# A change to a kernel

A Trainium2 kernel in Tile. Each change is traced through the code before it is run; then its result is given, and at the end why.

## The inputs

From the reference program:

~~~python
kernel_name = 'mk_conv_seq_d2_conv_nchw256_7e3a4a'
~~~

The reference program's inputs, by name, type and shape:

~~~text
x: float32 [2, 256, 64, 64]
L0_conv_mask: float32 [2, 1, 32, 32]
L0_conv_Wq: float32 [256, 256]
L0_conv_bq: float32 [256]
L0_conv_Wk: float32 [256, 256]
L0_conv_bk: float32 [256]
L0_conv_Wv: float32 [256, 256]
L0_conv_bv: float32 [256]
L0_conv_Wf: float32 [256, 512]
L0_conv_bf: float32 [256]
L1_conv_qkv_w: float32 [256, 768]
L1_conv_qkv_b: float32 [768]
L1_conv_out_w: float32 [256, 256]
L1_conv_out_b: float32 [256]
L1_conv_ca_w1: float32 [256, 64]
L1_conv_ca_b1: float32 [64]
L1_conv_ca_w2: float32 [64, 256]
L1_conv_ca_b2: float32 [256]
L1_conv_sa_w1: float32 [64, 4, 7, 7]
L1_conv_sa_b1: float32 [64]
L1_conv_bn1_g: float32 [64]
L1_conv_bn1_b: float32 [64]
L1_conv_bn1_m: float32 [64]
L1_conv_bn1_v: float32 [64]
L1_conv_sa_w2: float32 [256, 1, 7, 7]
L1_conv_sa_b2: float32 [256]
L1_conv_bn2_g: float32 [256]
L1_conv_bn2_b: float32 [256]
L1_conv_bn2_m: float32 [256]
L1_conv_bn2_v: float32 [256]
~~~

## The kernel

This version passes the check below. Parts that the changes do not touch are left out, as marked.

~~~python
import math
from collections import deque
from contextlib import ExitStack
import concourse.bass as bass
import concourse.tile as tile
from concourse import mybir
from concourse.masks import make_identity
from concourse._compat import with_exitstack
F32 = mybir.dt.float32
I32 = mybir.dt.int32
AF = mybir.ActivationFunctionType
ALU = mybir.AluOpType
AX = mybir.AxisListType
PSUM = bass.MemoryType.PSUM
B, C, H, W = 2, 256, 64, 64
N = H * W
P = 128
KC = C // P
CH = 512
NCHUNK = N // CH
HEADS0, HD0 = 8, 32
NPAIR = HEADS0 // 2
HG = 4
NMB = N // P
PB = 4
NPIECE = NMB // PB
AHEAD = 2
EB = 8
DN = 8
EARLY = 9
HEADS1, HD1 = 4, 64
WS = 8
NW = W // WS
CR = 64
KS, PAD = 7, 3
WP = W + 2 * PAD
RB = 30
BLOCKS = ((0, 0, 24), (17, 24, 40), (34, 40, 64))
HALVES = (slice(0, 64), slice(64, 128))
NG = C // 4
UG = 4
UQ = UG // 4
NU = NG // UG
UW = UG * KS
EPS = 1e-5
ROOM = 4 * len(BLOCKS) * UG * WP
SCALE0 = 1.0 / math.sqrt(HD0)
SAFE = 60.0
@with_exitstack
def conv_seq_kernel(ctx: ExitStack, tc: tile.TileContext, a, out):
    nc = tc.nc
    const = ctx.enter_context(tc.tile_pool(name="const", bufs=1))
    dram = ctx.enter_context(tc.tile_pool(name="dram", bufs=1, space=bass.MemoryType.DRAM))
    psum = ctx.enter_context(ExitStack())
    ps = {}
    def psum_layout(name, pairs, ones):
        psum.close()
        for k, n in (("pair", pairs), ("one", ones)):
            ps[k] = psum.enter_context(
                tc.tile_pool(name=f"ps{name}{k}", bufs=n, space=PSUM)
            )
    def psum2(name):
        return ps["pair"].tile([P, 2, CH], F32, tag="s", name=name)
    def psum1(name):
        return ps["one"].tile([P, CH], F32, tag="h", name=name)
    psum_layout("0", 3, 2)
    ident = const.tile([P, P], F32, name="ident")
    make_identity(nc, ident)
    ones = const.tile([P, P], F32, name="ones")
    nc.gpsimd.memset(ones, 1.0)
    headsum = const.tile([P, 32], F32, name="headsum")
# ... lines 72 to 74 left out
    keysum = const.tile([P, HEADS0, 4, HEADS0], F32, name="keysum")
# ... lines 76 to 78 left out
    foldsum = const.tile([P, 3, 4, HEADS0], F32, name="foldsum")
# ... lines 80 to 85 left out
    xo = const.tile([P, KC, WS, WP], F32, name="xo")
    nc.gpsimd.memset(xo, 0.0)
    cbias1 = const.tile([P, NU], F32, name="cbias1")
    q_s = {
        (b, c): dram.tile([P, KC * CH], F32, name=f"qs_{b}_{c}")
# ... lines 91 to 93 left out
    inv_s = {
        (b, c): dram.tile([HG, KC, 4, P], F32, name=f"invs_{b}_{c}")
# ... lines 96 to 98 left out
    mask_s = dram.tile([B, NCHUNK, CH], F32, name="masks")
    x_s = dram.tile([B, len(BLOCKS), P, NG, WP], F32, name="xs")
    w_s = dram.tile([NU, P, 2 * 32 * UW], F32, name="ws")
    k_s, v_s = (
        {
            (b, g, p): dram.tile([P, PB * P], F32, name=f"{n}s_{b}_{g}_{p}")
# ... lines 105 to 111 left out
    def weight(name, shape, src):
        t = const.tile(shape, F32, name=name)
        pending.append((t, src))
        return t
    wf = weight("WfT", [P, 2 * KC, C], a["WfT"].rearrange("(k p) o -> p k o", p=P))
# ... lines 117 to 124 left out
    cb1 = const.tile([P, 1], F32, name="ca_b1")
    cw2 = const.tile([P, C], F32, name="ca_w2")
    for h in range(2):
        pending.append((cb1[64 * h : 64 * h + 64], a["ca_b1"]))
        pending.append((cw2[64 * h : 64 * h + 64], a["ca_w2"]))
    zero_s = dram.tile([P, 2 * 32 * UW], F32, name="zeros")
    r1_s = dram.tile([32 + 4, NU, UW], F32, name="r1s")
    r2_s = dram.tile([32 + 4, NU, 4, UW // 4], F32, name="r2s")
    def prepare(mk, cwp):
        h2 = H // 2
        m3s, mhs = [], []
        for b in range(B):
            m3 = mk.tile([h2, 3, h2 + 2], F32, tag="m3", name=f"m3_{b}")
# ... lines 138 to 144 left out
            nc.gpsimd.dma_start(m3[h2 - 1 : h2, 2, 1 : h2 + 1], a["mask"][b][h2 - 1 : h2, :])
            m3s.append(m3)
        rows = 32 + 4
        bn1 = cwp.tile([rows, NG, 5], F32, name="bn1")
# ... lines 149 to 151 left out
        raw1 = cwp.tile([rows, NG, KS], F32, name="raw1")
        src = a["sa_w1"].rearrange("(h g) k (y x) -> h k y g x", h=2, y=KS)
        for q in range(4):
            nc.gpsimd.dma_start(raw1[KS * q : KS * q + KS], src[q % 2, q // 2])
        yield
        bj = cwp.tile([P, NU, 5], F32, name="bj")
        src = a["bn1"].rearrange("(u j) s o -> j u (s o)", j=4)
        for j in range(4):
            nc.gpsimd.dma_start(bj[32 * j : 32 * j + 32], src[j].partition_broadcast(32))
        bn2 = cwp.tile([rows, 2, 16, 10], F32, name="bn2")
        nc.gpsimd.memset(bn2, 1.0)
        src = a["bn2"].rearrange("(h q j) s k -> h j q (s k)", h=2, j=4)
        for j in range(4):
            for h in range(2):
                nc.gpsimd.dma_start(
                    bn2[KS * j : KS * j + KS, h], src[h, j].partition_broadcast(KS)
                )
                nc.gpsimd.dma_start(bn2[32 + j : 33 + j, h], src[h : h + 1, j])
        yield
        raw2 = cwp.tile([rows, 16, 4, KS], F32, name="raw2")
        src = a["sa_w2"].rearrange("(h q j) k (y x) -> h k j y q x", h=2, j=4, y=KS)
        for i in range(4):
            for j in range(4):
                nc.gpsimd.dma_start(
                    raw2[KS * j : KS * j + KS, :, i, :], src[i % 2, i // 2, j]
                )
        m1 = cwp.tile([rows, NG, KS], F32, name="m1")
        nc.gpsimd.memset(m1, 0.0)
        m2 = cwp.tile([rows, NU, 4, UQ, KS], F32, name="m2")
        nc.gpsimd.memset(m2, 0.0)
        zero = cwp.tile([P, 2 * 32 * UW], F32, name="zero")
# ... lines 183 to 191 left out
        for b, m3 in enumerate(m3s):
            nc.vector.tensor_copy(m3[:, :, 0:1], m3[:, :, 1:2])
            nc.vector.tensor_copy(m3[:, :, h2 + 1 : h2 + 2], m3[:, :, h2 : h2 + 1])
            mid = mk.tile([h2, h2 + 2], F32, tag="mid", name=f"mid_{b}")
            nc.vector.tensor_scalar_mul(mid, m3[:, 1], 0.75)
            mv = mk.tile([h2, 2, h2 + 2], F32, tag="mv", name=f"mv_{b}")
            mh = mk.tile([h2, 2, h2, 2], F32, tag="mh", name=f"mh_{b}")
# ... lines 199 to 202 left out
            m75 = mk.tile([h2, 2, h2], F32, tag="m75", name=f"m75_{b}")
# ... lines 204 to 229 left out
        ):
            g, beta, mean, var, cbias = (t[:, :, i] for i in range(5))
            sc, sh = (cwp.tile(list(g.shape), F32, name=name + i) for i in ("_sc", "_sh"))
            nc.vector.tensor_scalar_add(sc, var, EPS)
            norms.append((g, beta, mean, cbias, sc, sh))
        for n in norms:
            nc.scalar.activation(n[4], n[4], AF.Sqrt)
# ... lines 237 to 257 left out
        for i in range(4):
            h, k = i % 2, i // 2
            v = sc2.rearrange("p (h q) k -> p h q k", h=2)[:, h, :, k]
            nc.vector.tensor_mul(
                m2[0:nd, :, i],
                raw2[0:nd, :, i, :].rearrange("p (u q) x -> p u q x", q=UQ),
                v[0:nd].rearrange("p (u q) -> p u q", q=UQ).unsqueeze(3).to_broadcast(
                    [nd, NU, UQ, KS]
                ),
            )
# ... lines 268 to 278 left out
    def spread(row, n):
        f = row.shape[-1]
        return row.rearrange("p u f -> u p f").to_broadcast([NU, n, f])
    def bands():
        band1 = w_s.rearrange("u p (m f) -> u (p m) f", f=UW)
        band2 = w_s.rearrange("u p (m f) -> u (p m) f", f=UW // 4)
        for u in range(NU):
            nc.sync.dma_start(w_s[u], zero_s)
            yield
# ... lines 288 to 310 left out
    nm = const.tile([P, B * NCHUNK // 4], F32, name="nm")
    flag = const.tile([1, 1], I32, name="flag")
    warm = const.tile([1, 1], F32, name="warm")
    with (
        tc.tile_pool(name="mk", bufs=2) as mk,
        tc.tile_pool(name="w0", bufs=1) as w0,
        tc.tile_pool(name="st0", bufs=2) as st0,
        tc.tile_pool(name="x0", bufs=1) as x0,
        tc.tile_pool(name="cw", bufs=1) as cwp,
        tc.manual_schedule(),
    ):
        idle = w0.tile([P, CH], F32, name="idle")
# ... lines 323 to 327 left out
        for n in ("WqT", "WkT", "WvT"):
            t = w0.tile([P, KC, C], F32, name=n)
            src = a[n].rearrange("(k p) o -> p k o", p=P)
            for kc in range(KC if n == "WqT" else 1):
                ks = slice(kc, kc + 1) if n == "WqT" else slice(0, KC)
                nc.scalar.dma_start(t[:, ks], src[:, ks])
            wqk.append(t)
        wq, wk, wv = wqk
        bias = {}
        for n in ("bq", "bk"):
            t = w0.tile([P, KC], F32, name=n)
            src = a[n].rearrange("h d (g k) -> k (h d) g", g=KC)
            for k in range(2):
                nc.scalar.dma_start(t[64 * k : 64 * k + 64, :], src[k])
            bias[n] = t
        chunks = [(b, c) for b in range(B) for c in range(NCHUNK)]
        xs0 = []
        def load_chunk():
            if len(xs0) == len(chunks):
                return
            b, c = chunks[len(xs0)]
            x = x0.tile([P, KC, CH], F32, name=f"x0_{b}_{c}")
            src = a["x"][b].rearrange("(k p) h w -> p k (h w)", p=P)
            for kc in range(1 if xs0 else KC):
                ks = slice(0, KC) if xs0 else slice(kc, kc + 1)
                nc.sync.dma_start(x[:, ks], src[:, ks, c * CH : (c + 1) * CH])
            xs0.append(x)
        def norms(i, tops):
            s = psum1(f"nrm_{i}")
            for n in range(2 * KC):
                s_ = s[32 * n : 32 * n + 32, 0 : CH // 4]
                nc.tensor.matmul(
                    s_, headsum, tops[:, n].rearrange("p c n -> p (c n)"), start=True, stop=True
                )
            nc.vector.tensor_reduce(nm[:, i : i + 1], s[:, 0 : CH // 4], AX.X, ALU.max)
        prepared = prepare(mk, cwp)
        next(prepared)
        for _ in range(3):
            load_chunk()
        last = None
        for i, (b, c) in enumerate(chunks):
            load_chunk()
            x = xs0[i]
            sq = st0.tile([P, 2 * KC, CH], F32, tag="sq", name=f"sq_{b}_{c}")
            if i % 4 == 0:
                tops = st0.tile([P, 2 * KC, 4, CH // 16], F32, tag="top16", name=f"top16_{i}")
            for n, w in (("q", wq), ("k", wk)):
# ... lines 375 to 389 left out
                t = st0.tile([P, KC, CH], F32, tag=n, name=f"{n}st_{b}_{c}", bufs=3)
# ... lines 391 to 403 left out
            )
            if i > 4 and i % 4 == 2:
                norms(i // 4 - 1, last)
            if i % 4 == 3:
                last = tops
            for t, src in pending[4 * i : 4 * i + 4]:
                nc.scalar.dma_start(t, src)
            if i % 2 == 0:
                next(prepared, None)
        row = psum1("toprow")
        top = w0.tile([P, 1], F32, name="top")
        for i, (b, c) in enumerate(chunks):
# ... lines 416 to 429 left out
            for copy, ms in evict:
                v = st0.tile([P, KC, 4, P], F32, tag="v", name=f"vst_{b}_{c}_{ms.start}", bufs=3)
# ... lines 432 to 443 left out
            elif i == 4:
                nc.tensor.matmul(row[0:1, 0:P], top, ident, start=True, stop=True)
                qk2 = w0.tile([1, 2], F32, name="qk2")
# ... lines 447 to 449 left out
                prod = w0.tile([1, 1], F32, name="prod")
                nc.vector.tensor_mul(prod, qk2[:, 0:1], qk2[:, 1:2])
                nc.vector.tensor_scalar(flag, prod, (SAFE / SCALE0) ** 2, None, ALU.is_le)
            elif i == 6:
                s = psum1("bvf")
                for oc in range(KC):
# ... lines 456 to 463 left out
                nc.vector.tensor_add(bf, s[:, 0:KC], bf)
            next(prepared, None)
            if i == len(chunks) - 4:
                for _ in prepared:
                    pass
                nc.scalar.activation(warm, ones[0:1, 0:1], AF.Exp)
    psum.close()
    def by_columns(out, weights, x, start, stop):
        for o in range(0, weights.shape[-1], 32):
            nc.tensor.matmul(
                out[o : o + 32], weights[:, o : o + 32], x, start=start, stop=stop
            )
    def pipeline(arm, shifted, pools):
        fp, xpool, gp, wp, avp, ctx_conv = pools
        cpool = ctx_conv.enter_context(tc.tile_pool(name=f"conv{arm}", bufs=1))
        ep = ctx_conv.enter_context(tc.tile_pool(name=f"e{arm}", bufs=EB))
        att = ExitStack()
        kvp = att.enter_context(tc.tile_pool(name=f"kv{arm}", bufs=AHEAD + 1))
        qp = att.enter_context(tc.tile_pool(name=f"q{arm}", bufs=2))
        psum_layout(f"att{arm}", 2, 3)
        slots = [
            (b, c, g, m)
            for b in range(B)
            for c in range(NCHUNK)
            for g in range(KC)
            for m in range(NMB)
# ... lines 490 to 492 left out
        now = [0]
        later = deque()
        stages = deque()
        def at(delay, action):
            later.append((now[0] + delay, action))
        def load_piece(n):
            if n * PB >= len(slots):
                return
            b, c, g, m = slots[n * PB]
            p = m // PB
            nm_ = f"{arm}_{b}_{c}_{g}_{p}"
            k = kvp.tile([P, PB * P], F32, tag="k", name=f"k{nm_}")
            nc.sync.dma_start(k, k_s[b, g, p])
            v = kvp.tile([P, PB, P], F32, tag="v", name=f"v{nm_}")
            nc.sync.dma_start(v, v_s[b, g, p].rearrange("p (m d) -> p m d", m=PB))
            kts[b, c, g, p], vts[b, c, g, p] = k, v
        def load_q(b, c):
            q = qp.tile([P, KC, CH], F32, tag="q", name=f"q{arm}_{b}_{c}")
            nc.sync.dma_start(q, q_s[b, c].rearrange("p (g n) -> p g n", g=KC))
            qts[b, c] = q
        def load_x(b, c):
            x = xpool.tile([P, KC, CH], F32, tag="x", name=f"x{arm}_{b}_{c}")
            src = a["x"][b].rearrange("(k p) h w -> p k (h w)", p=P)
            nc.sync.dma_start(x, src[:, :, c * CH : (c + 1) * CH])
            xts[b, c] = x
            mc = gp.tile([P, CH], F32, tag="mc", name=f"mc{arm}_{b}_{c}")
            nc.sync.dma_start(mc, mask_s[b, c].partition_broadcast(P))
            mts[b, c] = mc
        def row_max(b, c, g):
            q = qts[b, c]
            mx = gp.tile([P, 4, HG, NCHUNK], F32, tag="mx", name=f"mx{arm}_{b}_{c}_{g}")
            for p in range(NPIECE):
                k = kvp.tile([P, PB * P], F32, tag="k", name=f"kx{arm}_{b}_{c}_{g}_{p}")
# ... lines 526 to 542 left out
            neg = gp.tile([P, 4, HG], F32, tag="neg", name=f"neg{arm}_{b}_{c}_{g}")
            nc.vector.tensor_reduce(neg, mx, AX.X, ALU.max, negate=True)
            rows = gp.tile([P, CH], F32, tag="rows", name=f"rows{arm}_{b}_{c}_{g}")
# ... lines 546 to 557 left out
            return rows
        shift = [None]
        def scores(i):
            b, c, g, m = slots[i]
            if shifted and m == 0:
                shift[0] = row_max(b, c, g)
            k, q = kts[b, c, g, m // PB], qts[b, c]
# ... lines 565 to 582 left out
            e = es[i] = ep.tile([P, HG, CH], F32, tag="e", name=f"e{arm}_{i}")
            def exp(tile, h):
                nc.scalar.activation(e[:, h, :], tile, AF.Exp, scale=SCALE0)
# ... lines 586 to 588 left out
        def fold(total, b, c, g):
            if g == 0:
                t = cpool.tile([P, 2 * 32 * UW], F32, tag="w0", name=f"fold{arm}_{b}_{c}")
# ... lines 592 to 602 left out
        def products(i):
            b, c, g, m = slots[i]
            chains = 1 if (b, c) == (B - 1, NCHUNK - 1) else 2
            folded = (b, c) < (B - 1, NCHUNK - 2)
            if m == 0:
                acc[0] = avp.tile([P, CH], F32, tag="av", name=f"av{arm}_{i}")
                acc[1] = ep.tile([P, HG, CH], F32, tag="sum", name=f"sum{arm}_{i}", bufs=3)
                totals[b, c, g] = acc[1]
                if chains == 2:
                    room = cpool.tile([P, ROOM], F32, tag="room", name=f"odd{arm}_{i}")
# ... lines 613 to 622 left out
            else:
                total = acc[1 + m % chains]
                nc.vector.tensor_add(total, first.pop(m % chains, total), e)
            if stop and chains == 2:
                nc.vector.tensor_add(acc[1], acc[1], acc[2])
            if stop:
                if g == 0:
                    fts[b, c] = fp.tile([P, KC, CH], F32, tag="f", name=f"f{arm}_{b}_{c}")
                f = fts[b, c]
                nc.scalar.copy(f[:, g, :], av)
                if folded:
                    fold(totals.pop((b, c, g)), b, c, g)
                if g == 0:
                    return
                both = [] if folded else [totals.pop((b, c, gg)) for gg in range(KC)]
                parts = folds.pop((b, c), [])
                inv = fp.tile([P, P], F32, tag="inv", name=f"inv{arm}_{i}")
                rd = fp.tile([P, KC, 4, P], F32, tag="rd", name=f"rd{arm}_{i}")
                def denominators():
                    s = psum2(f"dn{arm}_{i}")
                    terms = [
                        (keysum[:, h].rearrange("p i h -> p (i h)"), both[h // HG][:, h % HG, :])
                        for h in range(HEADS0 if both else 0)
                    ]
                    terms += [(foldsum[:, n], part) for n, part in enumerate(parts)]
                    for n, (weights, x) in enumerate(terms):
                        for q in range(4):
                            r = slice(32 * q, 32 * q + 32)
                            nc.tensor.matmul(
                                s[r, 0, 0:P],
                                weights,
                                x[:, q * P : (q + 1) * P],
                                start=(n == 0),
                                stop=(n == len(terms) - 1),
                            )
                    nc.scalar.copy(inv, s[:, 0, 0:P])
                def store_inv(engines):
                    for q in range(4):
                        engines[q % len(engines)].dma_start(
                            inv_s[b, c][:, :, q].rearrange("h g n -> g h n"),
                            inv[32 * q : 32 * q + HEADS0],
                        )
                def spread(engines):
                    for h in range(HG):
                        engines[h % len(engines)].dma_start(
                            rd[32 * h : 32 * h + 32].rearrange("p g q n -> p (g q n)"),
                            inv_s[b, c][h].rearrange("g q n -> (g q n)").partition_broadcast(32),
                        )
                late = EB + 1 if (b, c) == (0, 0) else 0
                wait = DN + 2 * folded
                at(wait, denominators)
                at(wait + 1, lambda: nc.vector.reciprocal(inv, inv))
                queues = (nc.gpsimd,)
                if (b, c) == (B - 1, NCHUNK - 1):
                    queues = (nc.sync, nc.gpsimd)
                at(wait + 1, lambda: store_inv(queues))
                at(wait + 1, lambda: spread(queues))
                at(wait + 7 + late, lambda: nc.vector.tensor_mul(f, f, rd.rearrange("p g q n -> p g (q n)")))
        def stage(b, c):
            x, f = xts.pop((b, c)), fts.pop((b, c))
            tag = f"{arm}_{b}_{c}"
            mc = mts.pop((b, c))
            s = psum2(f"hy{tag}")
            t = gp.tile([P, KC, CH], F32, tag="t", name=f"t{tag}")
            x1 = gp.tile([P, KC, CH], F32, tag="x1", name=f"x1{tag}")
            xw = [x[:, kc, :].rearrange("p (r w c) -> p w r c", r=WS, w=NW) for kc in range(KC)]
            for half in range(2):
                for oc in range(KC):
                    for kc in range(KC * half, KC * half + KC):
                        by_columns(
                            s[:, oc, :],
                            wf[:, kc, oc * P : (oc + 1) * P],
                            f[:, kc - KC, :] if half else xw[kc],
                            start=(kc == 0),
                            stop=(kc == 2 * KC - 1),
                        )
            for oc in range(KC):
                nc.scalar.activation(
                    t[:, oc, :], s[:, oc, :], AF.Identity, bias=bf[:, oc : oc + 1]
                )
            for oc in range(KC):
# ... lines 704 to 726 left out
            gt = gp.tile([P, half], F32, tag="g", name=f"g{tag}")
# ... lines 728 to 740 left out
            t = gp.tile([P, KC, CH], F32, tag="t", name=f"sg{tag}")
# ... lines 742 to 749 left out
            u = wp.tile([P, KC, CH], F32, tag="u", name=f"u{tag}")
# ... lines 751 to 769 left out
            def project_out(hc, s):
                qk = wp.tile([P, 2, CH], F32, tag=f"qk{hc}", name=f"qk{tag}_{hc}")
                for j in range(2):
                    n = KC * j + hc
                    nc.scalar.activation(
                        qk[:, j, :],
                        s[:, j, :],
                        AF.Identity,
                        bias=bqkv[:, n : n + 1],
                        scale=0.5 * HD1**-0.5 if j == 0 else 0.5,
                    )
                qks.append(qk)
            project_out(0, project(0))
            yield True
# ... lines 784 to 790 left out
                            r = slice(64 * h, 64 * h + 64)
                            p = 64 * ((w + t) % 2)
                            tok = slice(t * P + 64 * w, t * P + 64 * w + 64)
                            at0 = 64 * (4 * hc + t)
                            nc.tensor.matmul(
                                s[p : p + 64, h, at0 : at0 + 64],
                                qk[r, 0, tok],
                                qk[r, 1, tok],
                                start=True,
                                stop=True,
                            )
            e = wp.tile([P, 16, 64], F32, tag="ew", name=f"ew{tag}")
            nc.scalar.copy(e.rearrange("p (h n) k -> p h (n k)", h=2), s)
            mx = gp.tile([P, 16], F32, tag="mxw", name=f"mxw{tag}")
            nc.vector.tensor_reduce(mx, e, AX.X, ALU.max)
            nc.vector.tensor_sub(e, e, mx.unsqueeze(2).to_broadcast([P, 16, 64]))
            yield True
            v = wp.tile([P, 4, C], F32, tag="vw", name=f"vw{tag}")
            s = psum2(f"vw{tag}")
            sv = s.rearrange("p a (t o) -> p (a t) o", t=2)
            for t in range(4):
                for kc in range(KC):
                    by_columns(
                        sv[:, t, :],
                        u[:, kc, t * P : (t + 1) * P],
                        wqkv[:, kc, 2 * C : 3 * C],
                        start=(kc == 0),
                        stop=(kc == KC - 1),
                    )
            nc.scalar.activation(e, e, AF.Exp)
            nc.scalar.copy(v, sv)
            rs = gp.tile([P, 16], F32, tag="rsw", name=f"rsw{tag}")
            nc.vector.tensor_reduce(rs, e, AX.X, ALU.add)
            nc.vector.reciprocal(rs, rs)
            nc.vector.tensor_mul(e, e, rs.unsqueeze(2).to_broadcast([P, 16, 64]))
            yield True
            s = psum2(f"pt{tag}")
            st = s.rearrange("p a (t c h q) -> p a t c h q", t=2, c=KC, h=2)
            for hc in range(KC):
                for h in range(2):
                    for tt in range(2):
                        for odd in range(2):
                            for w in range(2):
                                r = slice(64 * w, 64 * w + 64)
                                p = 64 * ((w + odd) % 2)
                                nc.tensor.matmul(
                                    st[r, odd, tt, hc, h, :],
                                    e[p : p + 64, 8 * h + 4 * hc + 2 * tt + odd, :],
                                    ident[p : p + 64, p : p + 64],
                                    start=True,
                                    stop=True,
                                )
            pt = wp.tile([P, 2, 2, KC, 2, 64], F32, tag="pt", name=f"pt{tag}")
            nc.scalar.copy(pt, st)
            yield True
            s = psum2(f"o{tag}")
            o = s.rearrange("p w (a t q) -> p w a t q", a=KC, t=4)
            for hc in range(2):
                for t in range(4):
                    for w in range(2):
                        for h in range(2):
                            n = 2 * hc + h
                            r = slice(64 * w, 64 * w + 64)
# ... lines 854 to 860 left out
            ots = wp.tile([P, KC, CH], F32, tag="ew", name=f"ot{tag}")
# ... lines 862 to 870 left out
            y = gp.tile([P, KC, CH], F32, tag="t", name=f"y{tag}")
# ... lines 872 to 875 left out
                        wo[:, kc, oc * P : (oc + 1) * P],
                        ots[:, kc],
                        start=(kc == 0),
                        stop=(kc == KC - 1),
                    )
            for oc in range(KC):
                nc.scalar.activation(y[:, oc, :], s[:, oc, :], AF.Identity, bias=bo[:, oc : oc + 1])
            yield
            for oc in range(KC):
                nc.vector.tensor_add(
                    xo[:, oc, :, PAD : PAD + W].rearrange("p r (w c) -> p w r c", c=WS),
                    y[:, oc, :].rearrange("p (w r c) -> p w r c", w=NW, r=WS),
                    u[:, oc, :].rearrange("p (w r c) -> p w r c", w=NW, r=WS),
                )
            last = (b, c) == (B - 1, NCHUNK - 1)
            parts = [(UG * 2, UG * 5), (UG * 5, NG), (0, UG * 2)] if last else [(0, NG)]
            for g0, g1 in parts:
                for oc in range(KC):
                    for n, (x0, _, _) in enumerate(BLOCKS):
                        r0, r1 = max(WS * c, x0 - 1), min(WS * c + WS, x0 + 31)
                        if r0 >= r1:
                            continue
                        for h in range(2):
                            q = 2 * oc + h
                            p = 32 * q + 1 - x0
                            eng = nc.sync if h == 1 and last else nc.gpsimd
                            eng.dma_start(
                                x_s[b, n, p + r0 : p + r1, g0:g1].rearrange("r g w -> g r w"),
                                xo[64 * h + g0 : 64 * h + g1, oc, r0 - WS * c : r1 - WS * c, :],
                            )
                if last and g0 == UG * 2:
                    staged[0](EARLY + 2)
        items = [(u, (0,)) for u in range(EARLY)] + [(u, (1,)) for u in range(2, EARLY)]
        items += [(u, (0, 1)) for u in range(EARLY, NU - 1)]
        items += [(NU - 1, (0,)), (NU - 1, (1,)), (1, (1,)), (0, (1,))]
        staged, held = [], deque()
        def convolve():
            nb = len(BLOCKS)
            early, xcs, ycs = [], [], []
            room = cpool.tile([P, ROOM], F32, tag="room", name=f"xe{arm}")
            room = room.rearrange("p (k n g w) -> p k n g w", k=4, n=nb, g=UG)
            for k in range(4):
                early.append(room[:, k])
            for k in range(2):
                t = cpool.tile([P, B * nb, WP], F32, name=f"yc{arm}{k}")
                nc.gpsimd.memset(t, 0.0)
                ycs.append(t)
            xs, ws, ys = {}, {}, {}
            weights = deque([*range(1, NU), 1])
            dst = out.rearrange("b (g i) r w -> b i r g w", i=4)
            def load_w(u):
                if u >= NU:
                    return
                n = 2 * 32 * UW
                if u == 0:
                    t = cpool.tile([P, n], F32, tag="w0", name=f"w{arm}{u}")
                else:
                    t = ep.tile([P, HG, CH], F32, tag="e", name=f"w{arm}{u}")
                    t = t.rearrange("p h n -> p (h n)")[:, 0:n]
                nc.sync.dma_start(t, w_s[u])
                ws[u] = t
            def load_x(k, queue=None):
                u, images = items[k]
                x = xs[k] = early[k % 4] if k < EARLY else xcs[(k - EARLY) % len(xcs)]
                for i, b in enumerate(images):
                    to = x[:, nb * i : nb * i + nb].rearrange("p n g w -> p n (g w)")
                    src = x_s[b, :, :, UG * u : UG * u + UG, :].rearrange("n p g w -> p n (g w)")
                    if queue is None:
                        nc.sync.dma_start(to, src)
                    else:
                        queue.extend((to[:, n], src[:, n]) for n in range(nb))
            def load_rows(k, queue=None):
                while len(xs) < min(k + 1, len(items)) and (
                    xcs or B - 1 not in items[len(xs)][1]
                ):
                    load_x(len(xs), queue)
            halves = {}
            def differences(k):
                if k >= len(items) or k in halves or len(items[k][1]) == 1 or k not in xs:
                    return
                n = B * nb * UG * WP
                dx = ep.tile([P, HG, CH], F32, tag="e", name=f"dx{arm}{k}")
                dx = dx.rearrange("p h n -> p (h n)")[:, 0:n]
                x = xs[k].rearrange("p n g w -> p (n g w)")
                nc.vector.tensor_sub(dx[:, 0 : n - 1], x[:, 0 : n - 1], x[:, 1:n])
                both = wp.tile([P, 2, CH], F32, tag="qk0", name=f"both{arm}{k}")
                both = both.rearrange("p n k -> p (n k)")[:, 0 : 32 * UG * 3]
                both = both.rearrange("p (m t) -> p m t", t=3)
                w = ws[items[k][0]][:, 0 : 32 * UW].rearrange("p (m d) -> p m d", d=KS)
                nc.vector.tensor_add(both, w[:, :, 0 : KS - 1 : 2], w[:, :, 1:KS:2])
                dx = dx.rearrange("p (n g w) -> p n g w", n=B * nb, g=UG)
                halves[k] = dx, both.rearrange("p (m g) t -> p g t m", g=UG)
            def conv1_pairs(k):
                u, images = items[k]
                differences(k)
                dx, both = halves.pop(k)
                n, c = B * nb, B * nb * W // 2
                w = ws[u][:, 0 : 32 * UW].rearrange("p (m g d) -> p g d m", g=UG, d=KS)
                s = psum1(f"c1{arm}{k}")
                last = avp.tile([P, CH], F32, tag="av", name=f"c1o{arm}{k}")
                even, mid, odd = s[:, 0:c], s[:, c : 2 * c], last[:, 0:c]
                terms = []
                for t in range(4):
                    pair = both[:, :, t] if t < 3 else w[:, :, KS - 1]
                    terms.append((mid, pair, xs[k], 2 * t + 1, t == 0, t == 3))
                for t in range(4):
                    terms.append((even, w[:, :, 2 * t], dx, 2 * t, t == 0, t == 3))
                for t in range(3):
                    terms.append((odd, w[:, :, 2 * t + 1], dx, 2 * t + 1, t == 0, t == 2))
                for out_, weights_, x, d, start, stop in terms:
                    for j in range(4):
# ... lines 987 to 993 left out
                t = wp.tile([P, 2, CH], F32, tag="qk1", name=f"yt{arm}{k}")
                t = t.rearrange("p n k -> p (n k)")[:, 0 : n * W]
                t = t.rearrange("p (m x) -> p m x", x=2)
                both = gp.tile([P, CH // 2], F32, tag="g", name=f"ym{arm}{k}")[:, 0:c]
# ... lines 998 to 1008 left out
            def conv1(k):
                if k >= len(items):
                    return
                u, images = items[k]
                if len(images) > 1:
                    return conv1_pairs(k)
                n = nb * len(images)
                w = ws[u][:, 0 : 32 * UW].rearrange("p (m g d) -> p g d m", g=UG, d=KS)
                if k % 2:
                    s = avp.tile([P, CH], F32, tag="av", name=f"c1{arm}{k}")
                else:
                    s = psum1(f"c1{arm}{k}")
                for d in range(KS):
                    for j in range(4):
                        nc.tensor.matmul(
                            s[32 * j : 32 * j + 32, 0 : n * W],
                            w[:, j, d, :],
                            xs[k][:, 0:n, j, d : d + W],
                            start=(d == 0),
                            stop=(d == KS - 1),
# ... lines 1029 to 1037 left out
            def blocks_of(k, t):
                if k < len(items) - 2:
                    return [t]
                return [t[:, :, n] for n in range(nb)]
            def conv2(k):
                u, images = items[k]
                n = nb * len(images)
                y = ys.pop(k)
                w = ws[u][:, 32 * UW :].rearrange("p (m d) -> p d m", d=KS)
# ... lines 1047 to 1059 left out
                for m in range(len(images)):
                    z = pool.tile([P, 4, nb * W], F32, tag="z", name=f"z{arm}{k}_{m}", bufs=4)
# ... lines 1062 to 1069 left out
                    for part in blocks_of(k, z):
                        nc.scalar.activation(part, part, AF.Copy, bias=0.25, scale=0.25)
                    zs.append(z)
                while held:
                    held.popleft()()
                return zs
            def gate(k, zs):
                u, images = items[k]
                for m in range(len(images)):
                    x = xs[k][:, nb * m : nb * m + nb, :, PAD : PAD + W]
                    x = x.rearrange("p n g x -> p g n x")
                    for z_, x_ in zip(blocks_of(k, zs[m]), blocks_of(k, x)):
                        nc.vector.tensor_mul(z_, z_, x_)
            def store(k, zs, queue):
                u, images = items[k]
                engines = (nc.gpsimd, nc.gpsimd, nc.sync)
                if k == len(items) - 1:
                    engines = (nc.scalar, nc.sync)
                elif k == len(items) - 2:
                    engines = (nc.sync, nc.scalar, nc.sync, nc.gpsimd)
                elif k >= len(items) - 4 or len(images) == 2:
                    engines = (nc.gpsimd, nc.sync)
                each = -(-3 * len(queue) // (nb * 4))
                stores = 0
                for m, b in enumerate(images):
                    for n, (x0, r0, r1) in enumerate(BLOCKS):
                        for i in range(4):
                            p = 32 * i + 1 - x0
                            stores += 1
                            args = (
                                dst[b, i, r0:r1, UG * u : UG * u + UG, :],
                                zs[m][p + r0 : p + r1, :, n, :],
                            )
                            eng = engines[stores % len(engines)]
                            for _ in range(each if eng is nc.sync else 0):
                                if queue:
                                    nc.sync.dma_start(*queue.popleft())
                            if eng is nc.scalar:
                                held.append(lambda a=args: nc.scalar.dma_start(*a))
                            else:
                                eng.dma_start(*args)
                while queue:
                    nc.sync.dma_start(*queue.popleft())
                if k == len(items) - 1:
                    while held:
                        held.popleft()()
            def last_rows(k):
                if not xcs:
                    for n in range(3):
                        t = ep.tile([P, HG, CH], F32, tag="sum", name=f"xl{arm}{n}", bufs=3)
                        t = t.rearrange("p h n -> p (h n)")[:, 0 : B * nb * UG * WP]
                        xcs.append(t.rearrange("p (n g w) -> p n g w", n=B * nb, g=UG, w=WP))
                    xcs.append(pool.tile([P, B * nb, UG, WP], F32, name=f"xl{arm}3"))
                    for n in (2, 0):
                        xcs.append(room[:, n : n + 2].rearrange("p k n g w -> p (k n) g w"))
                load_rows(k)
            staged.append(last_rows)
            load_rows(3)
            load_w(0)
            pool = yield
            for _ in range(6):
                load_w(weights.popleft())
            conv1(0)
            yield
            for k, (u, images) in enumerate(items):
                while len(xs) <= k + 1 < len(items):
                    if not xcs:
                        yield
                    else:
                        load_rows(len(xs))
                conv1(k + 1)
                yield
                z = conv2(k)
                yield
                gate(k, z)
                if k == 0:
                    first = z
                    continue
                queue = deque()
                if xcs:
                    load_rows(k + 4, queue if len(images) == 1 else None)
                elif k + 4 < EARLY:
                    load_rows(k + 4, queue)
                if k == 1:
                    store(0, first, deque())
                store(k, z, queue)
                if weights and (weights[0] <= 1 + EB or k >= EARLY + 5):
                    load_w(weights.popleft())
        def run_later():
            for _ in range(len(later)):
                due, action = later.popleft()
                if due <= now[0]:
                    action()
                else:
                    later.append((due, action))
        def run_stages():
            while stages:
                waits = next(stages[0], stages)
                if waits is not stages:
                    return waits
                stages.popleft()
        banded = bands()
        load_q(0, 0)
        for n in range(AHEAD):
            load_piece(n)
        load_x(0, 0)
        for i in range(2):
            scores(i)()
        for i, (b, c, g, m) in enumerate(slots):
            now[0] = i
            if (b, c, g, m) == (B - 1, NCHUNK - 1, 0, 12):
                for _ in banded:
                    pass
                conv = convolve()
                next(conv)
            if m % PB == 0:
                load_piece(i // PB + AHEAD)
            if g == KC - 1 and m == 0:
                nxt = (b, c + 1) if c + 1 < NCHUNK else (b + 1, 0)
                if nxt[0] < B:
                    load_q(*nxt)
            rest = scores(i + 2) if i + 2 < len(slots) else None
            products(i)
            if rest:
                rest()
            if g == KC - 1 and m == NMB - 1:
                late = 5 if (b, c) < (B - 1, NCHUNK - 2) else 0
                if (b, c) == (0, 0):
                    late = EB + 5
                elif (b, c) == (B - 1, NCHUNK - 2):
                    late = 4
                at(DN + 8 + late, lambda b=b, c=c: stages.append(stage(b, c)))
            run_later()
            if i % 5 == 1:
                next(banded, None)
            if i % 4 == 0:
                run_stages()
# ... lines 1207 to 1209 left out
        conv.send(att.enter_context(tc.tile_pool(name=f"late{arm}", bufs=1)))
        next(conv)
        while later:
            now[0] += 1
            run_later()
            if len(slots) + DN <= now[0] <= len(slots) + DN + 2:
                next(conv)
        while stages:
# ... lines 1218 to 1223 left out
    def arm(name, shifted):
        with (
            tc.tile_pool(name=f"f{name}", bufs=1) as fp,
            tc.tile_pool(name=f"x{name}", bufs=1) as xpool,
            tc.tile_pool(name=f"g{name}", bufs=1) as gp,
            tc.tile_pool(name=f"w{name}", bufs=1) as wp,
            tc.tile_pool(name=f"av{name}", bufs=1, space=PSUM) as avp,
            ExitStack() as ctx_conv,
            tc.manual_schedule(),
        ):
            pipeline(name, shifted, (fp, xpool, gp, wp, avp, ctx_conv))
    safe = nc.values_load(flag[0:1, 0:1], min_val=0, max_val=1)
    with tc.If(safe > 0) as cond:
# ... lines 1237 to 1239 left out
def _layout(inputs):
    import numpy as np
    t = {k: np.asarray(v) for k, v in inputs.items()}
    l0 = {k[len("L0_conv_") :]: v for k, v in t.items() if k.startswith("L0_conv_")}
    l1 = {k[len("L1_conv_") :]: v for k, v in t.items() if k.startswith("L1_conv_")}
    def cols(v):
        return v.reshape(-1, P).T
    def pairs(v):
        return v.reshape(NPAIR, 2, HD0).transpose(1, 2, 0)
    def shuffled(v):
        v = v.reshape((CR, 2, 2) + v.shape[1:])
        return np.moveaxis(v, (2, 0, 1), (0, 1, 2)).reshape((P, 2) + v.shape[3:])
    bn1 = np.stack([l1[n] for n in ("bn1_g", "bn1_b", "bn1_m", "bn1_v", "sa_b1")], 1)
    bn2 = np.stack([shuffled(l1[n]) for n in ("bn2_g", "bn2_b", "bn2_m", "bn2_v", "sa_b2")], 1)
    arrays = {
# ... lines 1255 to 1268 left out
        "ca_w1": l1["ca_w1"],
        "ca_b1": l1["ca_b1"][:, None],
        "ca_w2": l1["ca_w2"],
        "ca_b2": cols(l1["ca_b2"]),
        "sa_w1": shuffled(l1["sa_w1"].reshape(C, KS * KS)),
        "sa_w2": shuffled(l1["sa_w2"].reshape(C, KS * KS)),
        "bn1": bn1[:, :, None],
        "bn2": bn2,
    }
    return {k: np.ascontiguousarray(v) for k, v in arrays.items()}
def kernel(**inputs):
    import concourse.bacc as bacc
# ... lines 1281 to 1283 left out
    aps = {
        k: nc.dram_tensor(f"in_{k}_dram", v.shape, mybir.dt.from_np(v.dtype), kind="ExternalInput").ap()
        for k, v in arrays.items()
    }
    out = nc.dram_tensor("out_0_dram", (B, C, H, W), F32, kind="ExternalOutput").ap()
    with tile.TileContext(nc) as tc:
        conv_seq_kernel(tc, aps, out)
    r = run_bass_kernel_spmd(nc, [{f"in_{k}_dram": v for k, v in arrays.items()}], core_ids=[0])
    return r.results[0]["out_0_dram"]
~~~

## The check

Each version is built for the chip and then run in the instruction-level simulator with its race detector on. The run must end, and the outputs must be finite and agree with the reference within bounds. A version can fail by a data race, a semaphore race, a deadlock, NaN or inf, wrong values, a read of memory that it has not written, or a refusal by the build. The simulator fills memory that was never written with NaN and refuses most reads of bytes that still belong to an earlier tile. Tile gives a tile its slot at its first write; tiles of one tag take their slots in the order in which the code first writes them, while other ready work may be reordered; a deadlock over slots is found when the kernel is built.

## Change 1, to the kernel above

~~~diff
--- before.py
+++ after.py
@@ -669,7 +669,7 @@
                             inv_s[b, c][h].rearrange("g q n -> (g q n)").partition_broadcast(32),
                         )
                 late = EB + 1 if (b, c) == (0, 0) else 0
-                wait = DN + 2 * folded
+                wait = DN + 3 * folded
                 at(wait, denominators)
                 at(wait + 1, lambda: nc.vector.reciprocal(inv, inv))
                 queues = (nc.gpsimd,)
@@ -819,7 +819,7 @@
                     )
             nc.scalar.activation(e, e, AF.Exp)
             nc.scalar.copy(v, sv)
-            rs = gp.tile([P, 16], F32, tag="rsw", name=f"rsw{tag}")
+            rs = gp.tile([P, 16], F32, tag="mxw", name=f"rsw{tag}")
             nc.vector.tensor_reduce(rs, e, AX.X, ALU.add)
             nc.vector.reciprocal(rs, rs)
             nc.vector.tensor_mul(e, e, rs.unsqueeze(2).to_broadcast([P, 16, 64]))
@@ -904,10 +904,12 @@
                                 xo[64 * h + g0 : 64 * h + g1, oc, r0 - WS * c : r1 - WS * c, :],
                             )
                 if last and g0 == UG * 2:
-                    staged[0](EARLY + 2)
-        items = [(u, (0,)) for u in range(EARLY)] + [(u, (1,)) for u in range(2, EARLY)]
+                    staged[0](FIRST + 2)
+        items = [(u, (0,)) for u in (*range(EARLY), NU - 1)]
+        items += [(u, (1,)) for u in range(2, EARLY)]
         items += [(u, (0, 1)) for u in range(EARLY, NU - 1)]
-        items += [(NU - 1, (0,)), (NU - 1, (1,)), (1, (1,)), (0, (1,))]
+        items += [(NU - 1, (1,)), (1, (1,)), (0, (1,))]
+        FIRST = EARLY + 1
         staged, held = [], deque()
         def convolve():
             nb = len(BLOCKS)
@@ -921,7 +923,7 @@
                 nc.gpsimd.memset(t, 0.0)
                 ycs.append(t)
             xs, ws, ys = {}, {}, {}
-            weights = deque([*range(1, NU), 1])
+            weights = deque([*range(1, EARLY), NU - 1, *range(EARLY, NU - 1), 1])
             dst = out.rearrange("b (g i) r w -> b i r g w", i=4)
             def load_w(u):
                 if u >= NU:
@@ -929,6 +931,8 @@
                 n = 2 * 32 * UW
                 if u == 0:
                     t = cpool.tile([P, n], F32, tag="w0", name=f"w{arm}{u}")
+                elif u == NU - 1:
+                    t = pool.tile([P, n], F32, name=f"w{arm}{u}")
                 else:
                     t = ep.tile([P, HG, CH], F32, tag="e", name=f"w{arm}{u}")
                     t = t.rearrange("p h n -> p (h n)")[:, 0:n]
@@ -936,12 +940,14 @@
                 ws[u] = t
             def load_x(k, queue=None):
                 u, images = items[k]
-                x = xs[k] = early[k % 4] if k < EARLY else xcs[(k - EARLY) % len(xcs)]
+                x = xs[k] = early[k % 4] if k < FIRST else xcs[(k - FIRST) % len(xcs)]
                 for i, b in enumerate(images):
                     to = x[:, nb * i : nb * i + nb].rearrange("p n g w -> p n (g w)")
                     src = x_s[b, :, :, UG * u : UG * u + UG, :].rearrange("n p g w -> p n (g w)")
                     if queue is None:
                         nc.sync.dma_start(to, src)
+                    elif len(images) == 2:
+                        queue.append((to, src))
                     else:
                         queue.extend((to[:, n], src[:, n]) for n in range(nb))
             def load_rows(k, queue=None):
@@ -1147,13 +1153,13 @@
                     continue
                 queue = deque()
                 if xcs:
-                    load_rows(k + 4, queue if len(images) == 1 else None)
-                elif k + 4 < EARLY:
+                    load_rows(k + 4 + (k >= EARLY + 2), queue if len(images) == 1 else None)
+                elif k + 4 < FIRST:
                     load_rows(k + 4, queue)
                 if k == 1:
                     store(0, first, deque())
                 store(k, z, queue)
-                if weights and (weights[0] <= 1 + EB or k >= EARLY + 5):
+                if weights and (k < EARLY or k >= EARLY + 5):
                     load_w(weights.popleft())
         def run_later():
             for _ in range(len(later)):
~~~

### Trace

1. Hunks in order.
 - `wait = DN + 3 * folded`: denominators, reciprocal, store, spread and final multiply move one slot later in folded chunks.
 - `rs`: from tag "rsw" to "mxw" in `gp` (bufs=1, 64 B).
 - `staged[0](FIRST + 2)`, `items`, `FIRST`: item (15, image 0) moves to index 9.
 - `weights`: w15 moves between w8 and w9.
 - `load_w`: w15 goes to `pool` instead of tag "e".
 - `load_x`: threshold FIRST; two-image loads queue as one DMA per image.
 - `load_rows(k + 4 + (k >= EARLY + 2), ...)`: row prefetch one deeper from k=11.
 - The `load_w` condition becomes `k < EARLY or k >= EARLY + 5`.

2. Does the later `wait` overtake the stage? Folded: wait = 8+3 = 11, multiply at 11+7 = 18, stage appended at 8+8+5 = 21. For (0,0): multiply at 18+9 = 27, stage at 16+13 = 29. Unfolded chunks keep wait = 8. The multiply into `f` is still issued before `stages.append(stage(b, c))`. The `fold` body is partly left out, but the printed delays close this.

3. Does `rs` take the bytes of a live `mx`? The last reader of `mx` is `nc.vector.tensor_sub(e, e, mx...)`, issued before the first write of `rs`, `tensor_reduce(rs, e, ...)`, two yields later. Shapes match at [P, 16]. The next stage's `mx` comes after the multiply by `rs`, since `run_stages` runs the head stage to its end. Closed by that order.

4. Item indices. NG=64, NU=16, UW=28. New `items`: 0..8 are units 0..8 of image 0; 9 is unit 15 of image 0; 10..16 are units 2..8 of image 1; 17..22 are pairs 9..14; 23..25 are (15,1), (1,1), (0,1). The count is 10+7+6+3 = 26, as before. `load_rows(12)` from the last stage needs units 2, 3, 4, that is groups 8..19; the part just stored is (8, 20). That matches.

5. Row buffers. Early items use `early[k % 4]`: item 9 uses early[1], previously item 5, and is loaded at k=5 after `gate(5)`. From item 10 on, `xcs[(k - 10) % 6]` is used. At k=11, `load_rows(16)` puts item 15 in room[0:2] (items 8 and 9, gated by k=9) and item 16 in xcs[0] (item 10, gated at k=10). In general item k+5 takes the buffer of item k-1, whose gate precedes it. From k=21 the limit `min(k + 1, len(items))` caps the index. No row is overwritten before its reader is issued on these trips.

6. Queued pair loads. `queue.append((to, src))` carries the same APs that `nc.sync.dma_start(to, src)` uses in the direct branch. `store` drains with `while queue: nc.sync.dma_start(*queue.popleft())` in the same call sequence after `load_rows`, so nothing reads between. Shapes and engine are legal.

7. w15 in `pool`. `pool = yield` precedes the six first loads, and w15 is the ninth element, so the name is bound. Its DMA is issued at k=3, before `conv1(9)` at k=8. It is 1792 floats, 7168 B per partition. The printed late tiles give z 4 × 3072 plus xl 6720 = 19008 B; the new figure is 26176 B, against 20480 B of k, v and q in `att`. Several const shapes are left out, so the total cannot be formed.

8. Weight slots in tag "e". `ep` has bufs = EB = 8. The sequence is [1..8, 15, 9..14, 1]. The first six loads take w1..w6. k=0 hits `continue`. Then, under `k < EARLY`:
 - k=1: w7. k=2: w8; eight slots now hold w1..w8.
 - k=3: w15, in `pool`, no "e" slot.
 - k=4: w9, which can take the slot of w1: unit 1's only use of that tile is item 1, already issued, as the final item for unit 1 uses the reloaded copy.
 - k=5: w10. k=6: w11. k=7: w12. k=8: w13.
 The previous condition `weights[0] <= 1 + EB` stopped after w9 until k=14.

9. Which slots are free for w10..w13? After w9 the eight slots hold w2..w9. Tiles w2..w8 are read again by items 10..16 through `ws[u]` in `conv1`/`conv2`; w9 is read by item 17. So w10 needs w2 released after item 10, w11 needs w3 after item 11, w12 needs w4 after item 12, and w13 needs w5 after item 13. Four of these eight must be released before w13 is written, and the earliest four are those.

10. Can those releases happen while the loads wait? All weights come by `nc.sync.dma_start(t, w_s[u])`, and the arm runs under `tc.manual_schedule()`, so sync instructions keep code order. Sync's wait happens on its sequencer before dispatch: the Trainium skill on DMA states that DMA engines do not wait on semaphores and that the issuing sequencer does. So a blocked w10 holds every later sync load.
 Item 10's rows: if the last stage has not yet called `last_rows` by k=5, they are issued on sync behind w10, and w10 waits for item 10. That depends on left-out driver lines.

11. Is there an escape if `last_rows` ran earlier? It loads only to item 12. Inside the loop, with `xcs` set, k ≤ 8 gives `load_rows(k + 4)` ≤ 12, and the `while len(xs) <= k + 1` loop loads at most item 9 at k=8. Item 13's rows are first requested at k=9 by `load_rows(13, queue)`, which sends through `nc.sync`. The w13 DMA is issued at the end of k=8, ahead of it on sync. So w13 waits for w5's last reader, item 13's matmuls; those wait for item 13's rows; the rows sit behind w13. The cycle closes whatever the stage timing.

12. Could moving the first write help? Tiles of one tag are first written in code order, so `dx` or later weights cannot yield the slot, and `differences` only adds demand on the same eight. The left-out lines of `conv1`/`conv2` could not remove readers of w2..w8, since the printed `w = ws[u]...` appears in both for every single-image item.

13. Weighing. Timing shift, shared "mxw" tag, item order, row buffers and queued pairs close. The space for w15 is unproven, though a refusal there is only possible. The slot cycle over tag "e" is certain on every schedule: w13 at k=8 is ordered on sync before the rows that would free its slot, and w10 probably meets the same cycle earlier. The forecast is a deadlock over slots, expected at the build.

Verdict before the run: it deadlocks (chance of passing: 4 in 100).

### Result

The version deadlocked.

~~~text
DeadlockException: Deadlock detected!
Tile wa10_29033 (needed by I-29034, InstDMACopy from kernel.py::939) is waiting for a slot of tag 'e' of pool 'ea' (bufs=8); all of that tag's slots are held by wa2_28041, wa3_28043, wa4_28045, wa5_28047, wa6_28049, wa7_28382, wa8_28514, wa9_28852.
If the tiles on a line above must be live at the same time, raise bufs= for their tag or give some of them another tag.
  line 1295, in kernel: with tile.TileContext(nc) as tc:
~~~

## Trying a fix

Trace steps 8 to 10 found this: wa10 asks at k=5 for an "e" slot while wa2 to wa9 hold all eight, and wa2 waits for item 10. `k < EARLY` set it off. Early loads must stop after wa9, yet still include unit 15 for item 9.

~~~diff
--- before.py
+++ after.py
@@ -1160,5 +1160,5 @@
                     store(0, first, deque())
                 store(k, z, queue)
-                if weights and (k < EARLY or k >= EARLY + 5):
+                if weights and (weights[0] in (*range(2 + EB), NU - 1) or k >= EARLY + 5):
                     load_w(weights.popleft())
         def run_later():
~~~

Loads now run w7, w8, w15, w9 at k=1 to 4; w10 waits until k=14, when items 10 to 14 have freed w2 to w6. w10 to w14 and the second w1 follow at k=14 to 19, each at least two trips before conv1 needs it. Left-out lines that take "e" tiles or count items stay a risk. The larger one is space: w15 adds 7168 B per partition to the late pool, and the total cannot be formed. Chance of passing: 77 in 100.

The patched version passed the check.

The run confirms that stopping the tag "e" loads after w9 removes the slot deadlock, and that w15 fits in `pool`; the patched version was not run on a chip. The patch cures the fault for the check. It gives up the early loads of w10 to w13. More slots for "e" would be another remedy, at 8192 B each, with four of them to hold w10 to w13 as well; it was not tried, and nothing printed shows that the space is there. The other hunks were not tested alone.

## Why change 1 failed

The deciding rule is the slot count together with queue order: a load into a full rotating tag waits for a release, and under `tc.manual_schedule()` everything behind it on sync waits too. The order deadlocks when that release needs something behind the load. The Trainium skill on DMA puts that wait on the issuing sequencer. Before the change, `weights[0] <= 1 + EB` stopped the early loads at w9, whose slot came from w1, already read by item 1.

On a chip. The build stops while the instructions are being ordered, so no program exists and nothing reaches a chip.

The trace in hindsight. Steps 8 to 10 decided it and hold; the w13 load of step 11 stands behind w10 on sync and was not reached. Step 3 is wrong in one count: one yield, not two, lies between the `tensor_sub` that reads `mx` and the first write of `rs`, and the order it rests on is unchanged. Step 10 left w10 conditional on left-out driver lines; the message settles that w10 is the one that stuck, though not which wait of item 10 stands behind it. Step 7's open doubt over space for w15 is settled by the patched version, which keeps w15 in `pool` and passes. Steps 2 and 12 leaned in part on the unprinted parts of `fold`, `conv1` and `conv2`.

To carry over. When the condition for a prefetch into a full rotating tag is loosened, list the tiles held at each new load, find the item that last reads the one that can be released first, and check that nothing this item waits for, directly or through another engine, sits later on the same in-order queue: its own loads are the first to look at, but a store that frees a tile it needs counts as well.
